# A change to a kernel

A Trainium2 kernel in raw Bass. Each change is traced through the code before it is run; then its result is given, and at the end why.

## The inputs

From the reference program:

~~~python
kernel_name = 'mk_vit_tower_cls_d4_tok_img1024_r4_e944b1'
~~~

The reference program's inputs, by name, type and shape:

~~~text
x: float32 [8, 256, 256, 1]
cls_tok: float32 [1, 1, 256]
L0_tok_Wa: float32 [1024, 1]
L0_tok_ba: float32 [1]
L0_tok_Wd1: float32 [3072, 3]
L0_tok_bd1: float32 [3]
L0_tok_Wd2: float32 [12288, 3]
L0_tok_bd2: float32 [3]
L0_tok_Wd3: float32 [49152, 3]
L0_tok_bd3: float32 [3]
L0_attn_Wk: float32 [64, 256]
L0_attn_Wv: float32 [64, 256]
L0_attn_Wq: float32 [64, 256]
L0_attn_Wg: float32 [1, 256]
L0_attn_bg: float32 [1]
L0_attn_Wo: float32 [256, 64]
L0_ffn_norm_scale: float32 [256]
L0_ffn_w_router: float32 [8, 256]
L0_ffn_w_up: float32 [8, 1024, 256]
L0_ffn_w_down: float32 [8, 256, 512]
L1_attn_Wq_down: float32 [256, 1024]
L1_attn_Wk_down: float32 [256, 1024]
L1_attn_Wv_down: float32 [256, 1024]
L1_attn_Wq_up_c: float32 [64, 8]
L1_attn_Wq_up_e: float32 [64, 8]
L1_attn_Wk_up_c: float32 [64, 8]
L1_attn_Wk_up_e: float32 [64, 8]
L1_attn_Wv_up: float32 [64, 16]
L1_attn_Wc: float32 [256, 256]
L1_ffn_w_router: float32 [16, 256]
L1_ffn_gate_up_proj: float32 [16, 256, 1024]
L1_ffn_down_proj: float32 [16, 512, 256]
L1_ffn_w_gate: float32 [512, 256]
L1_ffn_w_up: float32 [512, 256]
L1_ffn_w_down: float32 [256, 512]
L2_attn_Win_f: float32 [1024, 256]
L2_attn_convw_f: float32 [512, 4]
L2_attn_convb_f: float32 [512]
L2_attn_Wx_f: float32 [80, 512]
L2_attn_Wdt_f: float32 [512, 16]
L2_attn_bdt_f: float32 [512]
L2_attn_Alog_f: float32 [512, 32]
L2_attn_Dp_f: float32 [512]
L2_attn_Wout_f: float32 [256, 512]
L2_attn_ln_g_f: float32 [256]
L2_attn_ln_b_f: float32 [256]
L2_attn_Win_b: float32 [1024, 256]
L2_attn_convw_b: float32 [512, 4]
L2_attn_convb_b: float32 [512]
L2_attn_Wx_b: float32 [80, 512]
L2_attn_Wdt_b: float32 [512, 16]
L2_attn_bdt_b: float32 [512]
L2_attn_Alog_b: float32 [512, 32]
L2_attn_Dp_b: float32 [512]
L2_attn_Wout_b: float32 [256, 512]
L2_attn_ln_g_b: float32 [256]
L2_attn_ln_b_b: float32 [256]
L2_attn_Wfuse: float32 [256, 512]
L2_attn_bfuse: float32 [256]
L2_ffn_gate_w: float32 [8, 256]
L2_ffn_down_w: float32 [8, 64, 256]
L2_ffn_down_b: float32 [8, 64]
L2_ffn_up_w: float32 [8, 256, 64]
L2_ffn_up_b: float32 [8, 256]
L3_attn_W_Q: float32 [256, 256]
L3_attn_W_K: float32 [256, 256]
L3_attn_W_V: float32 [256, 256]
L3_attn_W_K_prime: float32 [256, 256]
L3_attn_W_O: float32 [256, 256]
L3_attn_alpha: float32 []
L3_ffn_router_w: float32 [32, 256]
L3_ffn_router_b: float32 [32]
L3_ffn_weights1: float32 [32, 256, 64]
L3_ffn_bias1: float32 [32, 64]
L3_ffn_weights2: float32 [32, 64, 256]
L3_ffn_bias2: float32 [32, 256]
~~~

## The kernel

This version passes the check below. Parts that the changes do not touch are left out, as marked.

~~~python
from contextlib import ExitStack
import numpy as np
import concourse.bass as bass
from concourse import mybir
F32 = mybir.dt.float32
BF16 = mybir.dt.bfloat16
U32 = mybir.dt.uint32
ALU = mybir.AluOpType
ACT = mybir.ActivationFunctionType
AX = mybir.AxisListType.X
P = 128
B = 8
D = 256
C = D // P
IMG = 256
T = IMG + 1
TP = 3 * P
BANK = 512
NEG = -1.0e30
class Turn:
    def __init__(self, i, per, credit=0):
        self.i, self.per, self.credit = i, per, credit
    def __call__(self, n):
        return self.i * self.per + (n + self.credit)
def signal(nc, ctx, name):
    return ctx.enter_context(nc.semaphore(name))
class Link:
    def __init__(self, eng, sem):
        self.eng, self.sem, self.i, self.per, self.k, self.done = eng, sem, None, 0, 0, 0
    def __call__(self, ins):
        ins.then_inc(self.sem, 1)
        self.k += 1
        at = self.done + self.k
        self.eng.wait_ge(self.sem, at if self.i is None else self.i * self.per + at)
    def enter(self, i, per):
        self.done, self.k, self.i, self.per = self.done + self.k, 0, i, per
    def leave(self, rounds):
        assert self.k == self.per, (self.k, self.per)
        self.done, self.k, self.i = self.done + rounds * self.per, 0, None
def settle(eng, k):
    eng.sem_inc(k.passed, 1)
def clear(nc, k, sems):
    with nc.Block() as block:
        @block.vector
        def _(dve):
            for sem in [*sems, *k.shared]:
                dve.sem_clear(sem)
# ... lines 48 to 52 left out
        def _(sp):
            sp.dma_start(k.cls[:], cls_tok).then_inc(k.loads, 16)
            sp.wait_ge(k.loads, 16)
        @block.vector
        def _(dve):
            nc.vector.memset(k.ones[:], 1.0)
            nc.vector.memset(k.mean[:], 1.0 / D)
            nc.vector.memset(k.eps[:, 0:1], 1e-5)
            nc.vector.memset(k.eps[:, 1:2], 1e-6)
            nc.vector.memset(k.xb[:], 0.0)
            nc.vector.memset(k.ident[:], 0.0).then_inc(k.const_set, 1)
        @block.gpsimd
        def _(pool):
            pool.wait_ge(k.const_set, 1)
            nc.gpsimd.affine_select(out=k.ident[:], in_=k.ident[:], compare_op=ALU.not_equal, fill=1.0,
                                    base=0, pattern=[[-1, P]], channel_multiplier=1).then_inc(k.const_set, 1)
            pool.wait_ge(k.const_set, 2)
def section_tokens(nc, k, img, wa, wd, tok_b):
    rows = [IMG >> l for l in range(4)]
    cols = [8 >> l for l in range(4)]
    BB = 2
    G = 32
    with ExitStack() as ctx:
        sb = lambda name, shape: ctx.enter_context(nc.sbuf_tensor("tok_" + name, shape, F32))
# ... lines 77 to 91 left out
        sums = ctx.enter_context(nc.psum_tensor("tok_sums", [P, BANK], F32))
        back = nc.dram_tensor("tok_back", [B, D, IMG], F32).ap()
# ... lines 94 to 97 left out
        with nc.Block() as block:
# ... lines 99 to 114 left out
            def _(pe):
                pe.wait_ge(dots, 1)
                nc.tensor.matmul(sums[:, 0:20], group[:], part[:], start=True, stop=True).then_inc(summed, 1)
            @block.scalar
            def _(act):
                act.wait_ge(logits, 1)
                nc.scalar.activation(ex[:], lg[:], ACT.Exp).then_inc(exped, 1)
            @block.vector
            def _(dve):
# ... lines 124 to 133 left out
                for l in (1, 2, 3):
                    R, N = cols[l], rows[l]
# ... lines 136 to 163 left out
                ins.then_inc(dots, 1)
                dve.wait_ge(summed, 1)
                nc.vector.tensor_tensor(lg[:, 0:18].rearrange("p (l b s) -> p l b s", b=BB, s=3),
                                        sums[:, 0:18].rearrange("p (l b s) -> p l b s", b=BB, s=3),
# ... lines 168 to 172 left out
                link(nc.vector.tensor_reduce(mx[:], lg3, AX, ALU.max))
                nc.vector.tensor_tensor(lg3, lg3, mx[:].unsqueeze(2).broadcast_to([P, 6, 3]), ALU.subtract).then_inc(logits, 1)
                dve.wait_ge(exped, 1)
                nc.vector.tensor_scalar(ex[:, 18:20], ex[:, 18:20], 1.0, None, ALU.add)
# ... lines 177 to 188 left out
                for l in (3, 2, 1):
                    R, N = cols[l], rows[l]
# ... lines 191 to 209 left out
def layer_norm(nc, k, block, after=None):
    sq, rstd, ps = [k.ln_sq, k.ln_cen], k.ln_rstd, k.ln_ps
    def tensor(pe):
        def mean(i):
            if i:
                pe.wait_ge(k.ln_cent, i)
            for c in range(C):
                ins = nc.tensor.matmul(ps[:, 0, 0:T], k.mean[:], k.h[:, c, i:i + 1, :], start=(c == 0), stop=(c == C - 1))
            ins.then_inc(k.ln_mean, 1)
        def variance(i):
            pe.wait_ge(k.ln_sqd, i + 1)
            if i:
                pe.wait_ge(k.ln_log, i)
            for c in range(C):
                ins = nc.tensor.matmul(ps[:, 1, 0:T], k.mean[:], sq[i % 2][:, c, :], start=(c == 0), stop=(c == C - 1))
            ins.then_inc(k.ln_var, 1)
# ... lines 226 to 232 left out
        def square(i):
            act.wait_ge(k.ln_cent, i + 1)
            if i >= 2:
                act.wait_ge(k.ln_var, i - 1)
            nc.scalar.activation(sq[i % 2][:], k.x[:, :, i, :], ACT.Square).then_inc(k.ln_sqd, 1)
        def root(i):
            act.wait_ge(k.ln_var, i + 1)
            if i:
                act.wait_ge(k.ln_free, i + 1)
            nc.scalar.activation(rstd[:], ps[:, 1, 0:T], ACT.Ln, bias=k.eps[:, 0:1]).then_inc(k.ln_log, 1)
            act.wait_ge(k.ln_log, i + 1)
            nc.scalar.activation(rstd[:], rstd[:], ACT.Exp, scale=-0.5).then_inc(k.ln_std, 1)
# ... lines 245 to 249 left out
    def vector(dve):
        def center(i):
            dve.wait_ge(k.ln_mean, i + 1)
            nc.vector.tensor_tensor(k.x[:, :, i, :], k.h[:, :, i, :], ps[:, 0, 0:T].unsqueeze(1).broadcast_to([P, C, T]), ALU.subtract).then_inc(k.ln_cent, 1)
        def normalize(i):
            dve.wait_ge(k.ln_std, i + 1)
            nc.vector.tensor_tensor(k.x[:, :, i, :], k.x[:, :, i, :], rstd[:].unsqueeze(1).broadcast_to([P, C, T]), ALU.mult).then_inc(k.ln_free, 1)
        dve.sem_inc(k.ln_free, 1)
        center(0)
# ... lines 259 to 263 left out
def section_memory(nc, k, wqv, wk, wg, bg, wo):
    M = 64
    SC = 1.0 / (M ** 0.5) / (T ** 0.5)
    with ExitStack() as ctx:
        sb = lambda name, shape: ctx.enter_context(nc.sbuf_tensor("mem_" + name, shape, F32))
        ps = lambda name, shape: ctx.enter_context(nc.psum_tensor("mem_" + name, shape, F32))
# ... lines 270 to 286 left out
        with nc.Block() as block:
            @block.sync
            def _(sp):
                for dst, src in ((w_qv[:], wqv), (w_k[:], wk), (w_g[:], wg), (w_o[:], wo), (nbg[:], bg.partition_broadcast(P))):
                    sp.dma_start(dst, src).then_inc(s["w_in"], 16)
            @block.gpsimd
            def _(pool):
                nc.gpsimd.memset(mask[:], SC).then_inc(s["mask_set"], 1)
                pool.wait_ge(s["mask_set"], 1)
                nc.gpsimd.affine_select(out=mask[:], in_=mask[:], compare_op=ALU.is_ge, fill=0.0, base=0,
                                        pattern=[[1, T]], channel_multiplier=-1).then_inc(s["mask_set"], 1)
                with pool.Fori(0, B) as i:
                    pool.wait_ge(k.ln_free, i + 2)
                    pool.wait_ge(s["keys_out"], i + 1)
                    nc.gpsimd.tensor_copy(k.xb[:, :, 0:T], k.x[:, :, bass.ds(i, 1), :].rearrange("p c o t -> p c (o t)")).then_inc(s["x_in"], 1)
            @block.tensor
            def _(pe):
# ... lines 304 to 307 left out
                with pe.Fori(0, B) as i:
# ... lines 309 to 322 left out
                    nc.tensor.matmul(p_s1[:, 0:T - P], v_t[:, P:2 * P], q_t[:, P:T], start=True, stop=True)
                    nc.tensor.matmul(p_s1[0:1, 256:257], v_t[:, 2 * P:T], q_t[:, 2 * P:T], start=True, stop=True).then_inc(s["scored"], 1)
                    pe.wait_ge(s["weighed"], i + 1)
                    pe.wait_ge(s["keys_out"], i + 2)
                    nc.tensor.matmul(p_r[0:M, 0:T], keys[:, 0, :], wei[:, 0, :], start=True, stop=False)
                    nc.tensor.matmul(p_r[0:M, 0:T], keys[:, 1, :], wei[:, 1, :], start=False, stop=False)
                    nc.tensor.matmul(p_r[0:M, 0:T], keys[0:1, 2, :], wei[0:1, 2, :], start=False, stop=True).then_inc(s["readed"], 1)
                    pe.wait_ge(s["reads_out"], i + 1)
                    for c in range(C):
# ... lines 332 to 390 left out
TL = TP - P + 32
def section_attention(nc, k, tag, causal, scale, con, w_q, w_k, w_v, w_o, fold=None, rope=None, w_k2=None, alpha=None):
    A = 2 if w_k2 is not None else 1
    NQ = 2 + (A - 1)
    with ExitStack() as ctx:
        sb = lambda name, shape, dt=F32: ctx.enter_context(nc.sbuf_tensor(tag + "_" + name, shape, dt))
        ps = lambda name, shape: ctx.enter_context(nc.psum_tensor(tag + "_" + name, shape, F32))
        NR = 2 if rope else 1
# ... lines 399 to 420 left out
        NEGI, SH, SEL, MQ, MK = 0, 1, 3, 4, 5
# ... lines 422 to 424 left out
        NU = G * NQ + 2
        NS = HEADS * A
        NT = NU + 2 * NS
        NX = G * A + G + G * A
# ... lines 429 to 432 left out
        with nc.Block() as block:
# ... lines 434 to 453 left out
            def _(pool):
                pool.wait_ge(k.ln_free, B + 1)
                with pool.Fori(0, B) as i:
                    pool.wait_ge(s["x_free"], i + 1)
                    nc.gpsimd.tensor_copy(k.xb[:, :, 0:T], k.x[:, :, bass.ds(i, 1), :].rearrange("p c o t -> p c (o t)"))
                    nc.gpsimd.tensor_copy(xl[:], k.x[:, :, bass.ds(i, 1), T - 1:T].rearrange("p c o t -> p c (o t)").broadcast_to([P, C, P])).then_inc(s["x_in"], 1)
            @block.tensor
            def _(pe):
# ... lines 462 to 549 left out
                    def denominators(n):
                        pe.wait_ge(s["o_free"], o_free(n + 1))
                        pe.wait_ge(s["og_done"], og_done(n))
                        ins = nc.tensor.matmul(k.ln_ps[:, 0, 0:T], cst[:, SEL, :], os_[:, n % 2, :], start=True, stop=True)
                        ins.then_inc(s["r_done"], 1)
# ... lines 555 to 614 left out
                    def out_copy(m):
                        act.wait_ge(s["o_done"], o_done(m + 1))
                        act.wait_ge(s["og_done"], og_done(m - 1)) if m else None
                        nc.scalar.copy(os_[:, m % 2, :], po[:, 0:T]).then_inc(s["o_free"], 1)
# ... lines 619 to 740 left out
def DVE_LINKS(rope, A):
    return (G * 2 if rope else 0) + G * A + (G if A == 2 else 0)
def route_images(nc, k, s, r, E, w_r, top, p_l, p_t, gates, order):
    mx, ix, fx, hot, g, e = r["mx"], r["ix"], r["fx"], r["hot"], r["g"], r["e"]
    def pool_body(pool, i):
        if order is not None:
            pool.wait_ge(order, i + 2)
        pool.wait_ge(s["xb_free"], i + 1)
        nc.gpsimd.tensor_copy(k.xb[:, :, 0:T], k.x[:, :, bass.ds(i, 1), :].rearrange("p c o t -> p c (o t)")).then_inc(s["x_in"], 1)
    def tensor_body(pe, i):
        pe.wait_ge(s["x_in"], i + 1)
        pe.wait_ge(s["l_free"], i + 1)
        for t in range(3):
            for c in range(C):
                ins = nc.tensor.matmul(p_l[:, t * E:t * E + E], k.xb[:, c, t * P:t * P + P], w_r[:, c, :], start=(c == 0), stop=(c == C - 1))
        ins.then_inc(s["logits"], 1)
        pe.wait_ge(s["gated"], i + 1)
        pe.wait_ge(s["t_free"], i + 1)
        for t in range(3):
            ins = nc.tensor.transpose(p_t[0:E, t * P:t * P + P], g[:, t, :], k.ident[:])
        ins.then_inc(s["turned"], 1)
    def scalar_body(act, i):
        if top != "one":
            act.wait_ge(s["e_in"], i + 1)
            nc.scalar.activation(e[:], e[:], ACT.Exp).then_inc(s["e_out"], 1)
        act.wait_ge(s["turned"], i + 1)
        nc.scalar.copy(gates[0:E, bass.ds(i, 1), :].rearrange("e o t -> e (o t)"), p_t[0:E, 0:T]).then_inc(s["t_free"], 1)
    def vector_body(dve, link, i):
# ... lines 769 to 798 left out
        if top == "sigmoid1":
            nc.vector.tensor_tensor(g[:], hot[:, 0], mx[:, :, 0:1].broadcast_to([P, 3, E]), ALU.mult).then_inc(s["gated"], 1)
            return
        link(nc.vector.tensor_tensor(mx[:, :, 1:2], e[:], mx[:, :, 0:1], ALU.mult))
# ... lines 803 to 807 left out
ROUTE_SIGS = "x_in xb_free l_free logits gated t_free turned e_in e_out".split()
def route_tiles(sb, E):
    r = {n: sb(n, sh) for n, sh in (("lg", [P, 3, E]), ("mx", [P, 3, 8]), ("fx", [P, 3, 2]), ("hot", [P, 2, 3, E]),
                                    ("g", [P, 3, E]), ("e", [P, 3, 1]), ("iota", [P, E]), ("rb", [P, E]))}
    r["ix"] = sb("ix", [P, 3, 8], U32)
    return r
def section_moe(nc, k, tag, E, top, w_router, w_up, w_down, iota, scale=None, shared=False):
    HID = 512
    J = HID // P
    NE = E + (1 if shared else 0)
    rms = top == "softmax2"
    with ExitStack() as ctx:
        sb = lambda name, shape, dt=F32: ctx.enter_context(nc.sbuf_tensor(tag + "_" + name, shape, dt))
        ps = lambda name, shape: ctx.enter_context(nc.psum_tensor(tag + "_" + name, shape, F32))
# ... lines 822 to 838 left out
        g_dram = nc.dram_tensor(tag + "_gates_dram", [NE, B * T], F32).ap()
# ... lines 840 to 846 left out
        with nc.Block() as block:
            @block.sync
            def _(sp):
# ... lines 850 to 853 left out
                def load(e, u, win):
                    sp.dma_start(up[:, u], w_up[e] if isinstance(e, int) else w_up[bass.ds(e, 1)].rearrange("o p c f -> p (o c) f")).then_inc(win, 16)
                    sp.dma_start(down[:, u], w_down[e] if isinstance(e, int) else w_down[bass.ds(e, 1)].rearrange("o p c f -> p (o c) f")).then_inc(win, 16)
# ... lines 857 to 859 left out
                def load_e(e, u, win):
                    load(e, u, win)
                    row = g_dram[e] if isinstance(e, int) else g_dram[bass.ds(e, 1)].rearrange("o n -> (o n)")
                    sp.dma_start(gb[:, u].rearrange("p b t -> p (b t)"), row.partition_broadcast(P)).then_inc(win, 16)
                for u in range(2):
                    load_e(u, u, s["w_in%d" % u])
                NP = (NE - 2) // 2
# ... lines 867 to 882 left out
                def feed(n, q, v, u):
                    pool.wait_ge(s["d_done"], 2 * n + 1)
                    for o in range(2):
                        xo = k.x[:, :, bass.ds(q * 2 + o, 1), :].rearrange("p c o t -> p c (o t)")
                        go = gb[:, u, bass.ds(q * 2 + o, 1), :].broadcast_to([P, C, T])
                        ins = nc.gpsimd.tensor_tensor(xs[:, v, o], xo, go, ALU.mult)
                    ins.then_inc(s["xs_in"], 1)
# ... lines 890 to 928 left out
                def down_half(n, j, u):
                    for o in range(2):
                        pe.wait_ge(s["h_done"], n * (2 * J) + 2 * j + o + 3)
                        if j == 0:
                            pe.wait_ge(s["d_free"], 2 * n + o + 1)
                        for c in range(C):
                            ins = nc.tensor.matmul(p_d[o][:, c, 0:T], down[:, u, j, c * P:c * P + P], hid[:, o, j % 2, :],
                                                   start=(j == 0), stop=(j == J - 1))
                        if j == J - 1:
                            ins.then_inc(s["d_done"], 1)
# ... lines 939 to 1025 left out
DI, NS_, RK, KC = 512, 32, 16, 4
DJ = DI // P
NQ_ = 8
QN = NS_ // NQ_
TU = T + KC - 1
def section_mamba(nc, k, con, dirs, bfuse):
    with ExitStack() as ctx:
        sb = lambda name, shape, dt=F32: ctx.enter_context(nc.sbuf_tensor("ssm_" + name, shape, dt))
        ps = lambda name, shape: ctx.enter_context(nc.psum_tensor("ssm_" + name, shape, F32))
        w_in, w_x = sb("win", [P, C, 2 * DI]), sb("wx", [P, DJ, 2 * NS_ + RK])
        w_dt = sb("wdt", [2 * NS_ + RK, DI])
        w_out, w_fu = sb("wout", [P, DJ, D]), sb("wfu", [P, C, D])
        cols = sb("cols", [P, DJ, KC + 3])
        a_n = sb("an", [P, DJ, NS_])
        lnc = sb("lnc", [P, 3, C])
        eye3 = sb("eye3", [3 * NS_, NS_])
        sel = sb("sel", [3 * NS_, NS_, P], BF16)
        u_in = sb("uin", [P, DJ, TU])
        uc2, zs2, dt2, dtu2 = (sb(n, [P, 2, DJ, T]) for n in ("uc", "zs", "dt", "dtu"))
        bc_r = sb("bcr", [2 * NS_, T])
        part = sb("part", [2 * NS_, 3, T], BF16)
        bst2, cst2 = sb("bst", [3 * NS_, 2, T], BF16), sb("cst", [3 * NS_, 2, T], BF16)
        rank = sb("rank", [2 * NS_ + RK, T])
        cb = sb("cb", [P, NS_, T])
        da = sb("da", [P, 2, NQ_, T])
        hs = sb("hs", [P, 2, NQ_, T])
        hc = sb("hc", [P, 2, NQ_, T])
        e1, e2 = sb("e1", [P, DJ, T]), sb("e2", [P, DJ, T])
        pb = ps("pb", [P, 4, BANK])
        py = ps("py", [P, 2, BANK])
        pm = k.ln_ps
        names = ("w_in sel_set rates x_in x_free proj_done proj_free conv_done uc_done xd_done xd_out parts stacked dt_done "
                 "dt_free dt_exp dt_set c_done c_free b_done b_free da_done b_set hc_done y_free ys_done o_done o_out "
                 "t_done cent sqd var std normed f_done f_out head_link tail_link main_link act_head act_tail").split()
        s = {n: signal(nc, ctx, "ssm_" + n) for n in names}
        ln_tensor, ln_scalar, ln_vector = layer_norm(nc, k, None)
        NCH = DJ * QN
        def images(eng, body):
            body(0, 0, False, True)
            with eng.Fori(0, (B - 2) // 2) as m:
                body(2 * m + 1, 1, True, True)
                body(2 * m + 2, 0, True, True)
            body(B - 1, 1, True, False)
        def per_image(eng, sem, i, per):
            n = [0]
            def link(ins):
                n[0] += 1
                assert n[0] <= per
                ins.then_inc(sem, 1)
                eng.wait_ge(sem, i * per + n[0])
            return link
        for d, w in enumerate(dirs):
            n_w = 9 + (d == 0)
            with nc.Block() as block:
                @block.sync
                def _(sp):
                    for dst, src in ((w_in[:], w["win"]), (w_x[:], w["wx"]), (w_dt[2 * NS_:], w["wdt"]), (w_out[:], w["wout"]),
                                     (w_fu[:], w["wfu"]), (cols[:], w["cols"]), (a_n[:], w["alog"]), (lnc[:, 0:2], w["ln"]),
                                     (lnc[:, 2], bfuse)):
                        sp.dma_start(dst, src).then_inc(s["w_in"], 16)
                    if d == 0:
                        sp.dma_start(eye3[:], con["sel"]).then_inc(s["w_in"], 16)
                @block.gpsimd
                def _(pool):
                    if d == 0:
                        pool.wait_ge(k.ln_free, B + 1)
                    pool.sem_inc(s["hc_done"], 2)
                    def take(i):
                        dst = k.xb[:, :, 0:T] if d == 0 else k.xb[:, :, T - 1::-1]
                        nc.gpsimd.tensor_copy(dst, k.x[:, :, bass.ds(i, 1), :].rearrange("p c o t -> p c (o t)")).then_inc(s["x_in"], 1)
                    def body(i, v, before, after):
                        scanned, summed, c_free = Turn(i, 4 * NCH, 2), Turn(i, NCH, 2), Turn(i, NS_, 2)
                        for n in range(NCH):
                            j, q = n // QN, n % QN
                            if n == 2 and after:
                                pool.wait_ge(s["x_free"], i + 1)
                                settle(pool, k)
                                take(i + 1)
                            if j == 0:
                                pool.wait_ge(s["c_free"], c_free(NQ_ * (q + 1)))
                            pool.wait_ge(s["b_free"], scanned(4 * n + 4))
                            pool.wait_ge(s["y_free"], summed(n - 1))
                            nc.gpsimd.tensor_tensor(hc[:, n % 2], hs[:, n % 2], cb[:, q * NQ_:(q + 1) * NQ_, :], ALU.mult).then_inc(s["hc_done"], 1)
                    take(0)
                    images(pool, body)
                @block.tensor
                def _(pe):
                    if d == 0:
                        ln_tensor(pe)
                        pe.wait_ge(s["sel_set"], 1)
                    pe.wait_ge(s["w_in"], 16 * n_w)
                    def project(i, lo_, hi_):
                        pf = Turn(i, 8, 2)
                        for n in range(lo_, hi_):
                            pe.wait_ge(s["proj_free"], pf(n - 1))
                            for c in range(C):
                                ins = nc.tensor.matmul(pm[:, n % 2, 0:T], w_in[:, c, n * P:n * P + P], k.xb[:, c, 0:T], start=(c == 0), stop=(c == C - 1))
                            ins.then_inc(s["proj_done"], 1)
                    def b_c_rank(i, v):
                        pe.wait_ge(s["proj_free"], Turn(i, 8, 2)(8))
                        pe.wait_ge(s["uc_done"], i + 1)
                        for j in range(DJ):
                            ins = nc.tensor.matmul(pm[0:2 * NS_ + RK, 0, 0:T], w_x[:, j, :], uc2[:, v, j, :], start=(j == 0), stop=(j == DJ - 1))
                        ins.then_inc(s["xd_done"], 1)
                    def time_step(i):
                        pe.wait_ge(s["xd_out"], i + 1)
                        pe.wait_ge(s["parts"], 3 * i + 2)
                        r = slice(2 * NS_, 2 * NS_ + RK)
                        df = Turn(i, DJ, 2)
                        for j in range(DJ):
                            pe.wait_ge(s["dt_free"], df(j - 1))
                            nc.tensor.matmul(pm[:, j % 2, 0:T], w_dt[r, j * P:j * P + P], rank[r, :], start=True, stop=True).then_inc(s["dt_done"], 1)
                    def spread_c(i, v, q):
                        cf = Turn(i, NS_, 2)
                        if q == 0:
                            pe.wait_ge(s["dt_free"], Turn(i, DJ, 2)(DJ))
                        for n in range(NQ_ * q, NQ_ * q + NQ_):
                            pe.wait_ge(s["c_free"], cf(n - 1))
                            nc.tensor.matmul(pm[:, n % 2, 0:T], sel[:, n, :], cst2[:, v, :], start=True, stop=True).then_inc(s["c_done"], 1)
                    def spread_b(i, v, n):
                        bf_ = Turn(i, 4 * NCH, 2)
                        for m in range(4):
                            pe.wait_ge(s["b_free"], bf_(4 * n + m - 1))
                            for o in range(2):
                                st = (n % QN) * NQ_ + 2 * m + o
                                ins = nc.tensor.matmul(pb[:, 2 * (m % 2) + o, 0:T], sel[:, st, :], bst2[:, v, :], start=True, stop=True)
                            ins.then_inc(s["b_done"], 1)
                    def total(i, n):
                        j, q = n // QN, n % QN
                        pe.wait_ge(s["hc_done"], Turn(i, NCH, 2)(n + 1))
                        if q == 0:
                            pe.wait_ge(s["ys_done"], Turn(i, DJ, 2)(j - 1))
                        for m in range(NQ_):
                            ins = nc.tensor.matmul(py[:, j % 2, 0:T], k.ident[:], hc[:, n % 2, m, :], start=(q == 0 and m == 0), stop=(q == QN - 1 and m == NQ_ - 1))
                        ins.then_inc(s["y_free"], 1)
                    def tail(i, v, step):
                        if step == 0:
                            pe.wait_ge(s["ys_done"], Turn(i, DJ, 2)(DJ))
                            for c in range(C):
# ... lines 1165 to 1183 left out
                    def body(i, v, before, after):
                        pe.wait_ge(s["stacked"], i + 1)
                        for n in range(NCH):
                            spread_b(i, v, n)
                            if n < QN:
                                spread_c(i, v, n)
                            if before and n in (4, 5, 6, 8):
                                if n == 4:
                                    pe.wait_ge(s["c_free"], Turn(i, NS_, 2)(NS_))
                                tail(i - 1, 1 - v, {4: 0, 5: 1, 6: 2, 8: 3}[n])
                            if after:
                                if n == 9:
                                    if before:
                                        pe.wait_ge(s["f_out"], i)
                                    else:
                                        pe.wait_ge(s["c_free"], Turn(i, NS_, 2)(NS_))
                                    pe.wait_ge(s["x_in"], i + 2)
                                    project(i + 1, 0, 4)
                                if n == 11:
                                    project(i + 1, 4, 8)
                                if n == 12:
                                    b_c_rank(i + 1, 1 - v)
                                if n == 13:
                                    time_step(i + 1)
                            if n >= 2:
                                total(i, n - 2)
                        total(i, NCH - 2)
                        total(i, NCH - 1)
                    pe.wait_ge(s["x_in"], 1)
                    project(0, 0, 8)
                    b_c_rank(0, 0)
                    time_step(0)
                    images(pe, body)
                    pe.wait_ge(s["c_free"], Turn(B - 1, NS_, 2)(NS_))
                    for step in range(4):
                        tail(B - 1, 1, step)
                @block.scalar
                def _(act):
# ... lines 1222 to 1228 left out
                    act.sem_inc(s["proj_free"], 2)
                    act.sem_inc(s["c_free"], 2)
                    def take_u(i):
                        for n in range(DJ):
                            act.wait_ge(s["proj_done"], Turn(i, 8)(n + 1))
                            nc.scalar.copy(u_in[:, n, KC - 1:TU], pm[:, n % 2, 0:T]).then_inc(s["proj_free"], 1)
                    def take_z(i, v):
                        for n in range(DJ):
                            act.wait_ge(s["proj_done"], Turn(i, 8)(DJ + n + 1))
                            nc.scalar.activation(zs2[:, v, n, :], pm[:, n % 2, 0:T], ACT.Silu).then_inc(s["proj_free"], 1)
                        act.wait_ge(s["conv_done"], i + 1)
                        nc.scalar.activation(uc2[:, v], e1[:], ACT.Silu).then_inc(s["uc_done"], 1)
                        act.preload_act_table_set("natural_log_exp_and_others")
                    def stack(i, v):
                        act.wait_ge(s["xd_done"], i + 1)
                        r = slice(2 * NS_, 2 * NS_ + RK)
                        nc.scalar.copy(rank[r, :], pm[r, 0, 0:T]).then_inc(s["xd_out"], 1)
                        act.wait_ge(s["parts"], 3 * i + 3)
                        for m in range(3):
                            nc.scalar.copy(bst2[NS_ * m:NS_ * m + NS_, v, :], part[0:NS_, m, :])
                            ins = nc.scalar.copy(cst2[NS_ * m:NS_ * m + NS_, v, :], part[NS_:2 * NS_, m, :])
                        ins.then_inc(s["stacked"], 1)
                    def soften(i, v):
                        hlink = per_image(act, s["act_head"], i, 2)
                        act.wait_ge(s["dt_free"], Turn(i, DJ, 2)(DJ))
                        hlink(nc.scalar.activation(e1[:], dt2[:, v], ACT.Abs))
                        hlink(nc.scalar.activation(e1[:], e1[:], ACT.Exp, scale=-1.0))
                        nc.scalar.activation(e2[:], e1[:], ACT.Ln, bias=k.ones[:, 0:1]).then_inc(s["dt_exp"], 1)
                    def tail(i, step):
                        if step == 0:
                            act.wait_ge(s["o_done"], i + 1)
                            nc.scalar.copy(k.ln_sq[:], pm[:, :, 0:T]).then_inc(s["o_out"], 1)
                        if step == 1:
                            act.wait_ge(s["cent"], i + 1)
                            nc.scalar.activation(k.ln_sq[:], k.ln_cen[:], ACT.Square).then_inc(s["sqd"], 1)
                        if step == 2:
                            act.wait_ge(s["var"], i + 1)
                            per_image(act, s["act_tail"], i, 1)(nc.scalar.activation(k.ln_rstd[:], pm[:, 1, 0:T], ACT.Ln, bias=k.eps[:, 0:1]))
                            nc.scalar.activation(k.ln_rstd[:], k.ln_rstd[:], ACT.Exp, scale=-0.5).then_inc(s["std"], 1)
                    def body(i, v, before, after):
                        act.wait_ge(s["dt_set"], i + 1)
                        for n in range(NCH):
                            j, q = n // QN, n % QN
                            if before or n:
                                act.wait_ge(s["b_free"], Turn(i, 4 * NCH, 2)(4 * n - 4))
                            for m in range(NQ_):
                                st = q * NQ_ + m
                                ins = nc.scalar.activation(da[:, n % 2, m, 1:T], dt2[:, v, j, 1:T], ACT.Exp, scale=a_n[:, j, st:st + 1])
                            ins.then_inc(s["da_done"], 1)
                            if n < QN:
                                for m in range(NQ_ * n, NQ_ * n + NQ_):
                                    act.wait_ge(s["c_done"], Turn(i, NS_)(m + 1))
                                    nc.scalar.copy(cb[:, m, :], pm[:, m % 2, 0:T]).then_inc(s["c_free"], 1)
                            if before and n in (4, 6, 7):
                                tail(i - 1, {4: 0, 6: 1, 7: 2}[n])
                            if after:
                                if n == 9:
                                    take_u(i + 1)
                                if n == 11:
                                    take_z(i + 1, 1 - v)
                                if n == 12:
                                    stack(i + 1, 1 - v)
                                if n == 13:
                                    soften(i + 1, 1 - v)
# ... lines 1293 to 1299 left out
                @block.vector
                def _(dve):
                    if d == 0:
                        ln_vector(dve)
                        dve.wait_ge(k.ln_free, B + 1)
                    link = Link(dve, k.dve_link)
                    link(nc.vector.memset(u_in[:, :, 0:KC - 1], 0.0))
                    link(nc.vector.memset(da[:, :, :, 0:1], 0.0))
                    dve.wait_ge(s["w_in"], 16 * n_w)
                    if d == 0:
                        nc.vector.tensor_copy(sel[:], eye3[:].unsqueeze(2).broadcast_to([3 * NS_, NS_, P])).then_inc(s["sel_set"], 1)
                    nc.vector.tensor_scalar_min(a_n[:], a_n[:], 83.0).then_inc(s["rates"], 1)
                    dve.sem_inc(s["b_free"], 2)
                    dve.sem_inc(s["y_free"], 2)
                    dve.sem_inc(s["ys_done"], 2)
                    dve.sem_inc(s["dt_free"], 2)
                    def conv(i, hlink):
                        dve.wait_ge(s["proj_free"], Turn(i, 8, 2)(DJ))
                        for j in range(DJ):
                            ins = nc.vector.tensor_scalar(e1[:, j, :], u_in[:, j, 0:T], cols[:, j, 0:1], cols[:, j, KC:KC + 1], ALU.mult, ALU.add)
                        hlink(ins)
                        for m in range(1, KC):
                            for j in range(DJ):
                                ins = nc.vector.scalar_tensor_tensor(out=e1[:, j, :], in0=u_in[:, j, m:m + T], scalar=cols[:, j, m:m + 1], in1=e1[:, j, :], op0=ALU.mult, op1=ALU.add)
                            if m < KC - 1:
                                hlink(ins)
                        ins.then_inc(s["conv_done"], 1)
                    def split(i, hlink):
                        dve.wait_ge(s["xd_done"], i + 1)
                        r = slice(0, 2 * NS_)
                        hlink(nc.vector.tensor_copy(part[:, 0, :], pm[r, 0, 0:T]))
                        dve.sem_inc(s["x_free"], 1)
                        nc.vector.tensor_tensor(bc_r[:], pm[r, 0, 0:T], part[:, 0, :], ALU.subtract).then_inc(s["parts"], 1)
                        dve.wait_ge(s["parts"], 3 * i + 1)
                        nc.vector.tensor_copy(part[:, 1, :], bc_r[:]).then_inc(s["parts"], 1)
                        dve.wait_ge(s["parts"], 3 * i + 2)
                        hlink(nc.vector.tensor_tensor(bc_r[:], bc_r[:], part[:, 1, :], ALU.subtract))
                        nc.vector.tensor_copy(part[:, 2, :], bc_r[:]).then_inc(s["parts"], 1)
                    def take_dt(i, v):
                        for j in range(DJ):
                            dve.wait_ge(s["dt_done"], Turn(i, DJ)(j + 1))
                            nc.vector.tensor_scalar(dt2[:, v, j, :], pm[:, j % 2, 0:T], cols[:, j, KC + 1:KC + 2], None, ALU.add).then_inc(s["dt_free"], 1)
                    def soften(i, v, hlink):
                        dve.wait_ge(s["dt_exp"], i + 1)
                        hlink(nc.vector.tensor_scalar(dtu2[:, v], e1[:], -0.5, 1.0, ALU.mult, ALU.add))
                        hlink(nc.vector.tensor_tensor(e1[:], e1[:], dtu2[:, v], ALU.mult))
                        hlink(nc.vector.tensor_tensor(e1[:], e1[:], e2[:], ALU.max))
                        hlink(nc.vector.scalar_tensor_tensor(out=dt2[:, v], in0=dt2[:, v], scalar=0.0, in1=e1[:], op0=ALU.max, op1=ALU.add))
                        hlink(nc.vector.tensor_tensor(dtu2[:, v], dt2[:, v], uc2[:, v], ALU.mult))
                        dve.sem_inc(s["dt_set"], 1)
                    def out_chunk(i, v, j):
                        dve.wait_ge(s["y_free"], Turn(i, NCH, 2)((j + 1) * QN))
                        nc.vector.scalar_tensor_tensor(out=uc2[:, v, j, :], in0=uc2[:, v, j, :], scalar=cols[:, j, KC + 2:KC + 3], in1=py[:, j % 2, 0:T], op0=ALU.mult, op1=ALU.add).then_inc(s["main_link"], 1)
                        dve.wait_ge(s["main_link"], Turn(i, DJ)(j + 1))
                        nc.vector.tensor_tensor(zs2[:, v, j, :], zs2[:, v, j, :], uc2[:, v, j, :], ALU.mult).then_inc(s["ys_done"], 1)
                    def tail(i, step):
                        if step == 0:
                            dve.wait_ge(s["t_done"], i + 1)
                            nc.vector.tensor_tensor(k.ln_cen[:], k.ln_sq[:], pm[:, 0, 0:T].unsqueeze(1).broadcast_to([P, C, T]), ALU.subtract).then_inc(s["cent"], 1)
                        if step == 1:
                            dve.wait_ge(s["std"], i + 1)
                            per_image(dve, s["tail_link"], i, 1)(nc.vector.tensor_tensor(k.ln_cen[:], k.ln_cen[:], k.ln_rstd[:].unsqueeze(1).broadcast_to([P, C, T]), ALU.mult))
                            for c in range(C):
                                ins = nc.vector.tensor_scalar(k.ln_cen[:, c, :], k.ln_cen[:, c, :], lnc[:, 0, c:c + 1], lnc[:, 1, c:c + 1], ALU.mult, ALU.add)
                            ins.then_inc(s["normed"], 1)
                        if step == 2:
                            dve.wait_ge(s["f_done"], i + 1)
                            for c in range(C):
                                hb = k.h[:, c, bass.ds(i, 1), :].rearrange("p o t -> p (o t)")
                                if d == 0:
                                    ins = nc.vector.scalar_tensor_tensor(out=hb, in0=pm[:, c, 0:T], scalar=lnc[:, 2, c:c + 1], in1=hb, op0=ALU.add, op1=ALU.add)
                                else:
                                    ins = nc.vector.tensor_tensor(hb, hb, pm[:, c, T - 1::-1], ALU.add)
                            ins.then_inc(s["f_out"], 1)
                    def body(i, v, before, after):
                        hlink = per_image(dve, s["head_link"], i + 1, 10)
                        for n in range(NCH):
                            j, q = n // QN, n % QN
                            dve.wait_ge(s["hc_done"], Turn(i, NCH, 2)(n - 1))
                            for m in range(4):
                                b2 = pb[:, 2 * (m % 2):2 * (m % 2) + 2, 0:T]
                                dve.wait_ge(s["b_done"], Turn(i, 4 * NCH)(4 * n + m + 1))
                                nc.vector.tensor_tensor(b2, b2, dtu2[:, v, j:j + 1, :].broadcast_to([P, 2, T]), ALU.mult).then_inc(s["b_set"], 1)
                                if m == 0:
                                    dve.wait_ge(s["da_done"], Turn(i, NCH)(n + 1))
                                dve.wait_ge(s["b_set"], Turn(i, 4 * NCH)(4 * n + m + 1))
                                for o in range(2):
                                    ins = nc.vector.tensor_tensor_scan(hs[:, n % 2, 2 * m + o, :], da[:, n % 2, 2 * m + o, :], b2[:, o, :], 0.0, ALU.mult, ALU.add)
                                ins.then_inc(s["b_free"], 1)
                            if q == 2 and j:
                                out_chunk(i, v, j - 1)
                            if n == 2 and before:
                                out_chunk(i - 1, 1 - v, DJ - 1)
                            if before and n in (5, 7, 8):
                                tail(i - 1, {5: 0, 7: 1, 8: 2}[n])
                            if after:
                                if n == 10:
                                    conv(i + 1, hlink)
                                if n == 12:
                                    split(i + 1, hlink)
                                if n == 13:
                                    take_dt(i + 1, 1 - v)
                                if n == 14:
                                    soften(i + 1, 1 - v, hlink)
# ... lines 1404 to 1413 left out
def section_adapters(nc, k, w_g, w_d, b_d, w_u, b_u):
    E, BN = 8, 64
    HC = E * BN // P
    with ExitStack() as ctx:
        sb = lambda name, shape, dt=F32: ctx.enter_context(nc.sbuf_tensor("ada_" + name, shape, dt))
        ps = lambda name, shape: ctx.enter_context(nc.psum_tensor("ada_" + name, shape, F32))
# ... lines 1420 to 1425 left out
        lg, ex = sb("lg", [P, E]), sb("ex", [P, E])
        st = sb("st", [P, 4])
        mx, ix, fx = sb("mx", [P, 8]), sb("ix", [P, 8], U32), sb("fx", [P, 2])
        hot = sb("hot", [P, 2, E])
# ... lines 1430 to 1437 left out
        with nc.Block() as block:
            @block.sync
            def _(sp):
                for dst, src in ((wg[:], w_g), (wd[:], w_d), (wu[:], w_u), (bd[:], b_d), (bu[:], b_u), (iota[:], k.iota[0:E].partition_broadcast(P))):
                    sp.dma_start(dst, src).then_inc(s["w_in"], 16)
# ... lines 1443 to 1484 left out
            def _(dve):
# ... lines 1486 to 1493 left out
                with dve.Fori(0, B) as i:
# ... lines 1495 to 1498 left out
                    link(nc.vector.tensor_reduce(st[:, 0:1], pl[:, 0:E], AX, ALU.max))
                    nc.vector.tensor_scalar(lg[:], pl[:, 0:E], st[:, 0:1], None, ALU.subtract).then_inc(s["sm_in"], 1)
                    dve.wait_ge(s["sm_out"], i + 1)
                    link(nc.vector.tensor_reduce(st[:, 1:2], ex[:], AX, ALU.add))
# ... lines 1503 to 1539 left out
def section_switch(nc, k, w_r, b_r, w_1, b_1, w_2, b_2):
    E, HID = 32, 64
    EP = E // 2
    with ExitStack() as ctx:
        sb = lambda name, shape, dt=F32: ctx.enter_context(nc.sbuf_tensor("sw_" + name, shape, dt))
        ps = lambda name, shape: ctx.enter_context(nc.psum_tensor("sw_" + name, shape, F32))
        r = route_tiles(sb, E)
        wr, w1, w2 = sb("wr", [P, C, E]), sb("w1", [P, EP, C, P]), sb("w2", [P, EP, D])
        b1, b2 = sb("b1", [P, EP]), sb("b2", [E, D])
# ... lines 1549 to 1554 left out
        py = ps("py", [P, C, BANK])
        p_l, p_t = ph[:, 0, :], ph[:, 1, :]
        g_dram = nc.dram_tensor("sw_gates_dram", [E, B, T], F32).ap()
# ... lines 1558 to 1560 left out
        with nc.Block() as block:
            @block.sync
            def _(sp):
                for dst, src in ((wr[:], w_r), (r["rb"][:], b_r.partition_broadcast(P)), (r["iota"][:], k.iota[0:E].partition_broadcast(P)),
                                 (w1[:], w_1), (w2[:], w_2), (b1[:], b_1), (b2[:], b_2)):
                    sp.dma_start(dst, src).then_inc(s["r_in"], 16)
                sp.wait_ge(s["t_free"], B + 1)
                sp.dma_start(g_dram, gates[:]).then_inc(s["g_out"], 16)
                sp.wait_ge(s["g_out"], 16)
                with sp.Fori(0, B) as i:
                    sp.wait_ge(s["gb_free"], i * EP + 2)
                    for half in range(2):
                        src = g_dram.rearrange("(q o) b t -> o b q t", o=2)[half, bass.ds(i, 1)].rearrange("u q t -> (u q) t")
                        sp.dma_start(gb[64 * half:64 * half + 64], src.partition_broadcast(64)).then_inc(s["gb_in"], 16)
            @block.gpsimd
            def _(pool):
                pool.wait_ge(k.ln_free, B + 1)
                with pool.Fori(0, B) as i:
                    pool_body(pool, i)
# ... lines 1580 to 1590 left out
                    def second(q):
                        pe.wait_ge(s["h_done"], hd(q + 1))
                        if q == 0:
                            pe.wait_ge(s["y_free"], i + 1)
                            for c in range(C):
                                nc.tensor.matmul(py[:, c, 0:T], b2[:, c * P:c * P + P], gi, start=True, stop=False)
                        for c in range(C):
                            ins = nc.tensor.matmul(py[:, c, 0:T], w2[:, q, c * P:c * P + P], hid[:, q % 2, :], start=False, stop=(q == EP - 1))
                        return ins
# ... lines 1600 to 1608 left out
            def _(act):
# ... lines 1610 to 1615 left out
                with act.Fori(0, B) as i:
                    for q in range(EP):
                        act.wait_ge(s["u_done"], i * EP + q + 1)
                        act.wait_ge(s["gb_free"], i * EP + q + 1)
                        nc.scalar.activation(hr[:, q % 2, :], ph[:, q % 2, 0:T], ACT.Relu, bias=b1[:, q:q + 1]).then_inc(s["u_free"], 1)
                    act.wait_ge(s["y_done"], i + 1)
                    nc.scalar.activation(yr[:], py[:, :, 0:T], ACT.Relu).then_inc(s["y_act"], 1)
# ... lines 1623 to 1647 left out
def build(nc, a, out, last):
    with ExitStack() as ctx:
        sb = lambda name, shape, dt=F32: ctx.enter_context(nc.sbuf_tensor(name, shape, dt))
# ... lines 1651 to 1667 left out
        k.ln_ps = ctx.enter_context(nc.psum_tensor("ln_ps", [P, 2, BANK], F32))
# ... lines 1669 to 1693 left out
            def _(sp):
                sp.dma_start(out, k.h[:]).then_inc(k.stored, 16)
                sp.wait_ge(k.stored, 16)
def kmajor(w):
    K, M = w.shape
    return np.ascontiguousarray(w.reshape(K // P, P, M).transpose(1, 0, 2))
def kmajors(w):
    E, K, M = w.shape
    return np.ascontiguousarray(w.reshape(E, K // P, P, M).transpose(0, 2, 1, 3))
def pad_rows(w):
    M = w.shape[1]
    q = w.reshape(G, J4, DH, M)
    return np.concatenate([q, np.zeros_like(q)], axis=2).reshape(G, P, M).transpose(1, 0, 2)
def pad_cols(w):
    K = w.shape[0]
    q = w.reshape(K, HEADS, DH)
    return kmajor(np.concatenate([q, np.zeros_like(q)], axis=2).reshape(K, HEADS * 32))
def rope_tables():
    freq = (1.0 / np.float32(10000.0) ** (np.arange(0, 8, 2, dtype=np.float32) / np.float32(8))).astype(np.float32)
    ang = np.arange(T, dtype=np.float32)[:, None] * freq[None, :]
    ang = np.concatenate([ang, ang], axis=1).T
    cos, sin = np.ones((32, T), np.float32), np.zeros((32, T), np.float32)
    cos[8:16] = np.cos(ang)
    sin[8:16] = np.sin(ang) * np.array([-1, 1] * 4, np.float32)[:, None]
    return np.stack([np.tile(cos, (4, 1)), np.tile(sin, (4, 1))], axis=1)
# ... lines 1719 to 1731 left out
def layouts(i):
# ... lines 1733 to 1781 left out
    a["sel"] = np.tile(np.eye(NS_, dtype=np.float32), (3, 1))
# ... lines 1783 to 1797 left out
LAST = 9
def kernel(**inputs):
    import concourse.bacc as _bacc
    from concourse.bass_utils import run_bass_kernel_spmd as _run
    nc = _bacc.Bacc("TRN2", target_bir_lowering=False, num_devices=1)
    arrays = layouts({n: np.asarray(v) for n, v in inputs.items()})
    aps = {n: nc.dram_tensor("in_" + n, v.shape, mybir.dt.from_np(v.dtype), kind="ExternalInput").ap() for n, v in arrays.items()}
    out = nc.dram_tensor("out", (P, C, B, T), F32, kind="ExternalOutput").ap()
    build(nc, aps, out, LAST)
    r = _run(nc, [{"in_" + n: v for n, v in arrays.items()}], core_ids=[0])
    return r.results[0]["out"].transpose(2, 3, 1, 0).reshape(B, T, D)
~~~

## The check

Each version is built for the chip and then run in the instruction-level simulator with its race detector on. The run must end, and the outputs must be finite and agree with the reference within bounds. A version can fail by a data race, a semaphore race, a deadlock, NaN or inf, wrong values, a read of memory that it has not written, or a refusal by the build. The simulator fills memory that was never written with NaN and refuses most reads of bytes that still belong to an earlier tile.

## Change 1, to the kernel above

~~~diff
--- before.py
+++ after.py
@@ -1094,7 +1094,7 @@
                         dst = k.xb[:, :, 0:T] if d == 0 else k.xb[:, :, T - 1::-1]
                         nc.gpsimd.tensor_copy(dst, k.x[:, :, bass.ds(i, 1), :].rearrange("p c o t -> p c (o t)")).then_inc(s["x_in"], 1)
                     def body(i, v, before, after):
-                        scanned, summed, c_free = Turn(i, 4 * NCH, 2), Turn(i, NCH, 2), Turn(i, NS_, 2)
+                        scanned, summed, c_free = Turn(i, NQ_ * NCH, 4), Turn(i, NCH, 2), Turn(i, NS_, 2)
                         for n in range(NCH):
                             j, q = n // QN, n % QN
                             if n == 2 and after:
@@ -1103,7 +1103,7 @@
                                 take(i + 1)
                             if j == 0:
                                 pool.wait_ge(s["c_free"], c_free(NQ_ * (q + 1)))
-                            pool.wait_ge(s["b_free"], scanned(4 * n + 4))
+                            pool.wait_ge(s["b_free"], scanned(NQ_ * n + NQ_))
                             pool.wait_ge(s["y_free"], summed(n - 1))
                             nc.gpsimd.tensor_tensor(hc[:, n % 2], hs[:, n % 2], cb[:, q * NQ_:(q + 1) * NQ_, :], ALU.mult).then_inc(s["hc_done"], 1)
                     take(0)
@@ -1143,13 +1143,11 @@
                             pe.wait_ge(s["c_free"], cf(n - 1))
                             nc.tensor.matmul(pm[:, n % 2, 0:T], sel[:, n, :], cst2[:, v, :], start=True, stop=True).then_inc(s["c_done"], 1)
                     def spread_b(i, v, n):
-                        bf_ = Turn(i, 4 * NCH, 2)
-                        for m in range(4):
-                            pe.wait_ge(s["b_free"], bf_(4 * n + m - 1))
-                            for o in range(2):
-                                st = (n % QN) * NQ_ + 2 * m + o
-                                ins = nc.tensor.matmul(pb[:, 2 * (m % 2) + o, 0:T], sel[:, st, :], bst2[:, v, :], start=True, stop=True)
-                            ins.then_inc(s["b_done"], 1)
+                        bf_ = Turn(i, NQ_ * NCH, 4)
+                        for m in range(NQ_):
+                            pe.wait_ge(s["b_free"], bf_(NQ_ * n + m - 3))
+                            st = (n % QN) * NQ_ + m
+                            nc.tensor.matmul(pb[:, m % 4, 0:T], sel[:, st, :], bst2[:, v, :], start=True, stop=True).then_inc(s["b_done"], 1)
                     def total(i, n):
                         j, q = n // QN, n % QN
                         pe.wait_ge(s["hc_done"], Turn(i, NCH, 2)(n + 1))
@@ -1270,7 +1268,7 @@
                         for n in range(NCH):
                             j, q = n // QN, n % QN
                             if before or n:
-                                act.wait_ge(s["b_free"], Turn(i, 4 * NCH, 2)(4 * n - 4))
+                                act.wait_ge(s["b_free"], Turn(i, NQ_ * NCH, 4)(NQ_ * n - NQ_))
                             for m in range(NQ_):
                                 st = q * NQ_ + m
                                 ins = nc.scalar.activation(da[:, n % 2, m, 1:T], dt2[:, v, j, 1:T], ACT.Exp, scale=a_n[:, j, st:st + 1])
@@ -1309,7 +1307,7 @@
                     if d == 0:
                         nc.vector.tensor_copy(sel[:], eye3[:].unsqueeze(2).broadcast_to([3 * NS_, NS_, P])).then_inc(s["sel_set"], 1)
                     nc.vector.tensor_scalar_min(a_n[:], a_n[:], 83.0).then_inc(s["rates"], 1)
-                    dve.sem_inc(s["b_free"], 2)
+                    dve.sem_inc(s["b_free"], 4)
                     dve.sem_inc(s["y_free"], 2)
                     dve.sem_inc(s["ys_done"], 2)
                     dve.sem_inc(s["dt_free"], 2)
@@ -1373,19 +1371,22 @@
                             ins.then_inc(s["f_out"], 1)
                     def body(i, v, before, after):
                         hlink = per_image(dve, s["head_link"], i + 1, 10)
+                        def load_b(g):
+                            b1 = pb[:, g % 4, 0:T]
+                            dve.wait_ge(s["b_done"], Turn(i, NQ_ * NCH)(g + 1))
+                            nc.vector.tensor_tensor(b1, b1, dtu2[:, v, g // (NQ_ * QN), :], ALU.mult).then_inc(s["b_set"], 1)
                         for n in range(NCH):
                             j, q = n // QN, n % QN
                             dve.wait_ge(s["hc_done"], Turn(i, NCH, 2)(n - 1))
-                            for m in range(4):
-                                b2 = pb[:, 2 * (m % 2):2 * (m % 2) + 2, 0:T]
-                                dve.wait_ge(s["b_done"], Turn(i, 4 * NCH)(4 * n + m + 1))
-                                nc.vector.tensor_tensor(b2, b2, dtu2[:, v, j:j + 1, :].broadcast_to([P, 2, T]), ALU.mult).then_inc(s["b_set"], 1)
+                            for m in range(NQ_):
+                                if m == 0 and n == 0:
+                                    load_b(0)
+                                if NQ_ * n + m + 1 < NQ_ * NCH:
+                                    load_b(NQ_ * n + m + 1)
                                 if m == 0:
                                     dve.wait_ge(s["da_done"], Turn(i, NCH)(n + 1))
-                                dve.wait_ge(s["b_set"], Turn(i, 4 * NCH)(4 * n + m + 1))
-                                for o in range(2):
-                                    ins = nc.vector.tensor_tensor_scan(hs[:, n % 2, 2 * m + o, :], da[:, n % 2, 2 * m + o, :], b2[:, o, :], 0.0, ALU.mult, ALU.add)
-                                ins.then_inc(s["b_free"], 1)
+                                dve.wait_ge(s["b_set"], Turn(i, NQ_ * NCH)(NQ_ * n + m + 1))
+                                nc.vector.tensor_tensor_scan(hs[:, n % 2, m, :], da[:, n % 2, m, :], pb[:, m % 4, 0:T], 0.0, ALU.mult, ALU.add).then_inc(s["b_free"], 1)
                             if q == 2 and j:
                                 out_chunk(i, v, j - 1)
                             if n == 2 and before:
~~~

### Trace

1. The hunks, in order.
- Pool `body`: `scanned` becomes `Turn(i, NQ_*NCH, 4)`; the `b_free` wait before the `hc` product becomes `scanned(NQ_*n + NQ_)`. Touches `hs`, `hc`.
- PE `spread_b`: one matmul per state into bank `pb[:, m % 4]`, a `b_done` increment each, wait `bf_(NQ_*n + m - 3)`.
- ACT `body`: the `b_free` wait before the `da` writes becomes `Turn(i, NQ_*NCH, 4)(NQ_*n - NQ_)`.
- DVE prologue: `b_free` credit 2 becomes 4.
- DVE `body`: new `load_b(g)` multiplies one bank in place by `dtu2` and increments `b_set`; it is issued one state ahead of the scan; each scan increments `b_free`.

2. Constants. DJ = 4, NQ_ = 8, QN = 4, NCH = 16, so 128 states per image. Let G = 128i + 8n + m. `b_done`, `b_set` each gain 128 per image. `b_free` = 4 + scans completed. Largest value: 8·128 + 4 = 1028; the passing code reached 8·64 + 2 = 514. The Trainium skill does not say what a semaphore's maximum count is. The lines that clear the semaphores between directions (1404 to 1413) and the ACT and DVE driver lines are left out.

3. PE overwrite of a bank. The wait is `b_free >= 128i + 8n + m - 3 + 4` = G + 1, meaning scans completed >= G - 3, so scans 0..G-4 are done. Bank: `m % 4` = G % 4 since 8n and 128i are multiples of 4. The previous user of the bank is state G - 4.
- G = 0..3: values 1..4, met by the credit.
- G = 4: value 5, scan 0 done, bank 0 free.
- G = 128 (image 1, n = 0): value 129, 125 scans, scan 124 used bank 0.
- G = 1023: value 1024, 1020 scans, scan 1019 used bank 3.
The multiply of G - 4 is covered too, since scan G - 4 waited on its `b_set`. Each matmul is `start=True, stop=True`, 257 fp32 columns in one 512-column bank.

4. `load_b(g)`. It waits `b_done >= 128i + g + 1`, the matmul of state g. The Trainium skill, "TensorE: Matmul & The Clock Gate", states that matmuls start and end in program order, so count g + 1 names that matmul. Bank `g % 4` agrees with PE. Index `g // 32`: g = 8n + m gives n // 4 = j; g = 31 gives 0, g = 32 gives 1, g = 127 gives 3. Operands: output and first input are the same PSUM AP [128, 257] fp32, second input SBUF [128, 257]; one PSUM tensor input, a 4-byte write. Legal.

5. Scan against the multiply. At (n=0, m=0): `load_b(0)`, `load_b(1)`, then wait `b_set >= 128i + 1`, scan 0 on bank 0. At g: `load_b(g+1)`, wait `b_set >= 128i + g + 1`, scan g. At g = 127 the guard 128 < 128 is false, no extra load; 128 increments per image match the Turn. Can the increment of `load_b(g+1)` stand in for that of `load_b(g)`? Both come from VectorE, whose queue the Trainium skill, "PSUM — Partial Sum Buffer", gives as strict FIFO, with engine-attached increments firing on completion; the value g + 1 needs g + 1 completed multiplies, and these run in one in-order queue. The neighbours of a scan touch banks (g+1)%4 and (g+2)%4, not its own. PE meanwhile may write state g+2 or g+3, and state g+4 only after scan g: no shared bank.

6. The load moved across the chunk edge. `load_b(8(n+1))` now issues at m = 7 of chunk n, before `hc_done` for n + 1, before `out_chunk`, `tail`, `conv`, `split`, `take_dt`, `soften`. It touches only `pb` and `dtu2[:, v]`. `soften(i+1, 1-v)` writes `dtu2[:, 1-v]`, the other slot. `dtu2[:, v]` for image i was written by `soften` at n = 14 of image i - 1, last under `hlink`, which waits for completion. The write-after-read on `dtu2[:, 1-v]`: last read by `load_b(127)` of image i - 1, covered by the `b_set` wait of scan 127. Closed by that wait.

7. Pool read of `hs[:, n % 2]`. Wait value 128i + 8n + 8 + 4: scans >= 128i + 8(n+1), all of chunk n. n = 0, i = 0: 12, eight scans. n = 15, i = 7: 1028, the final count, reachable. DVE's rewrite of `hs` is still guarded by the unchanged `hc_done` wait before the first scan of the chunk.

8. ACT rewrite of `da[:, n % 2]`. Wait value 128i + 8n - 8 + 4: scans >= 128i + 8(n-1), chunks through n - 2. n = 1, i = 0: value 4, the credit, slot 1 unused. n = 2: 12, chunk 0 scanned. n = 0, i = 1: 124, 120 scans, chunk 14 of image 0, slot 0. Same meaning as the old 4n - 4.

9. Deadlock from the look-ahead? Scan(8n+7) now waits for PE's first matmul of `spread_b(n+1)`. Everything PE does after `spread_b(n)` in iteration n must therefore not need the end of chunk n on DVE or DVE's work after chunk n.
- `total(i, n-2)`: needs `hc_done` for chunk n - 2 (scans done; `y_free` from total n - 4; `c_free` from ACT iteration n - 2 or earlier). For q == 0, `ys_done(j-1)` needs `out_chunk(j-2)`: total(8) at n = 10 needs j = 0, done after chunk 6; total(4) at n = 6 needs the previous image's last, after chunk 2; total(0) at n = 2 needs the previous image's j = 2, after its chunk 14.
- n < 4, `spread_c`: needs ACT copies in iteration n; ACT needs scans through n - 2 and `dt_set`. Pool's `take(i+1)` needs `x_free` i + 1, from `split(i)`, earlier.
- n = 4: tail 0 needs `ys_done` from after DVE chunk 2. n = 5: PE step 1 follows ACT n = 4. n = 6: step 2 follows `sqd`, ACT n = 6, which needs `cent` after DVE chunk 5; chunk 5 needs only `spread_b(6)`, issued before. n = 8: step 3 follows `normed`, after chunk 7. PE steps 1 to 3 are left out; these follow from the printed ACT and DVE sides.
- n = 9: `f_out` comes after DVE chunk 8, which needs `spread_b(9)` m = 0, issued first. `project` needs `take_u` at ACT n = 9, scans through 7.
- n = 11: `take_z`. n = 12: `uc_done` needs `conv` after chunk 10.

10. n = 13, `time_step(i+1)`. Waits `xd_out` (ACT `stack` at n = 12, after `xd_done`), `parts` 3(i+1)+2 (`split`, after DVE chunk 12, which needs `spread_b(13)` m = 0, already issued). Then the j loop: `dt_free >= 4(i+1) + 2 + (j-1)`. With credit 2 and 4(i+1) increments from earlier images, j = 0 and 1 pass. j = 2 needs 4(i+1) + 3; for i = 0 that is 7, while `dt_free` = 2 + 4 = 6. The seventh increment comes from `take_dt(i+1)`, on DVE under `if n == 13`, after all eight scans of chunk 13.

11. Does DVE reach it? In chunk 13, m = 7: 8·13 + 8 = 112 < 128, so `load_b(112)` waits `b_done >= 113`. That increment is the m = 0 matmul of `spread_b(0, 0, 14)`, which PE issues only after `time_step(1)` in iteration 13. `b_done` stays at 112. PE waits `dt_free >= 7`, DVE waits `b_done >= 113`; no other engine increments either. In the passing code chunk 13 needed only `spread_b(13)`, so DVE reached `take_dt` freely. The cycle is closed on every schedule, in image 0 with `after=True`, first direction.

12. Weighing. Banks, counts and credits agree, and no race or ambiguous wait was found before chunk 13. The new operands are legal, so a build refusal is unlikely. The cycle of steps 10 and 11 rests on printed lines and is certain. The forecast is a deadlock between PE in `time_step(1)` and DVE in `load_b(112)`.

Verdict before the run: it deadlocks (chance of passing: 2 in 100).

### Result

The version deadlocked.

~~~text
DeadlockException: Deadlock detected!
simulate(): machine quiescent with 58 timeline(s) still parked — deadlock:
  core 0 I-10396: parked on SemWait { wait: SyncWait { sync_type: semaphore, id: 229, ant_name: Some("ssm_b_done"), wait_mode: sem_ge_imm, wait_value: Some(113), wait_reg: None }, receive_overhead_ns: 7 }
  core 0 I-13056: parked on SemWait { wait: SyncWait { sync_type: semaphore, id: 97, ant_name: Some("barrier_Pool_Activation_PE_DVE_SP_release"), wait_mode: sem_ge_imm, wait_value: Some(1), wait_reg: None }, receive_overhead_ns: 0 }
  core 0 I-5063: parked on SemWait { wait: SyncWait { sync_type: semaphore, id: 230, ant_name: Some("ssm_b_free"), wait_mode: sem_ge_imm, wait_value: Some(116), wait_reg: None }, receive_overhead_ns: 8 }
  core 0 I-5946: parked on SemWait { wait: SyncWait { sync_type: semaphore, id: 224, ant_name: Some("ssm_dt_free"), wait_mode: sem_ge_imm, wait_value: Some(7), wait_reg: None }, receive_overhead_ns: 29 }
[cut]
~~~

## Trying a fix

Steps 10 and 11 found this fault: `ssm_dt_free` 7 is PE in `time_step(1)`, and `ssm_b_done` 113 is DVE in `load_b(112)`. Pool's `ssm_b_free` 116 lacks scan 111. The look-ahead must stop at the chunk edge, leaving `take_dt` reachable.

~~~diff
--- before.py
+++ after.py
@@ -1380,7 +1380,7 @@
                             dve.wait_ge(s["hc_done"], Turn(i, NCH, 2)(n - 1))
                             for m in range(NQ_):
-                                if m == 0 and n == 0:
-                                    load_b(0)
-                                if NQ_ * n + m + 1 < NQ_ * NCH:
+                                if m == 0:
+                                    load_b(NQ_ * n)
+                                if m + 1 < NQ_:
                                     load_b(NQ_ * n + m + 1)
                                 if m == 0:
~~~

Chunk 13 now needs only `spread_b(13)`, issued before `time_step`, so DVE reaches `take_dt`. Each chunk makes eight loads, so `b_set` still gains 128 per image and each scan's count holds. Banks and credits are unchanged. The early `b_set` increment of the next load is ordered after the counted one on VectorE. What remains is risk from left-out lines and the largest count, 1028; a pass is likely. Chance of passing: 90 in 100.

The patched version passed the check.

The run confirms that stopping the look-ahead at chunk edges frees `take_dt`, and that counts up to 1028 pass in the simulator; the patched version was not run on a chip. It cures the fault with more order than needed: the one-state look-ahead is given up at all 15 chunk edges of an image, though in the printed lines only the edge from chunk 13 to chunk 14 closes a cycle. Inside a chunk it remains.

## Why change 1 failed

The rule comes from the code's order of waits: once DVE waits for a chunk's first matmul before it ends the chunk before, nothing that PE waits on before that matmul may come from work that DVE does after that wait. Before the change, chunk 13 waited only for matmuls of its own `spread_b`, so DVE could always go on to `take_dt`.

A chip would hang too (not run): neither count can be reached, and the Trainium skill, "Debugging Trainium Hangs", lists unsatisfiable semaphore waits as a cause of hangs.

The trace in hindsight. Steps 10 and 11 decided it, and they hold.



Step 9's PE tail steps 1 to 3 rested on left-out lines, and step 10's starting count assumed that the left-out prologue runs `take_dt` for image 0. The message agrees with that count. The tail steps do not run in image 0 (`before` is false), so the failing run says nothing of them; the patched version ran them without a deadlock, but without the look-ahead across chunk edges. It keeps the largest count of step 2, which settles that doubt for the simulator only.

To carry over. When a consumer's wait is moved ahead across a loop-chunk edge in hand-scheduled semaphore code, check each iteration separately: whatever the producer waits on before issuing the next chunk's first item must not come from work the consumer does after the moved wait.
